# A change to a kernel

A Trainium2 kernel in raw Bass for eight cores. Each change is traced through the code before it is run; then its result is given, and at the end why.

## The inputs

From the reference program:

~~~python
kernel_name = 'mk_seq_preln_d1_jaxref_2048_9ac964'
def setup_inputs(seed: int = 0):
    np.random.seed(seed)
    _w = jnp.asarray
    def _L0_attn_setup():
        import jax, jax.numpy as jnp
        import numpy as np
        D_MODEL = 2048
        N_HEADS = 16
        N_KV_HEADS = 4
        HEAD_DIM = D_MODEL // N_HEADS
        ROPE_BASE = 10000.0
        def _rope_tables(T, head_dim):
            half = head_dim // 2
            theta = 1.0 / ROPE_BASE ** (jnp.arange(half, dtype=jnp.float32) / half)
            m = jnp.arange(T, dtype=jnp.float32)
            freqs = jnp.outer(m, theta)
            return (jnp.cos(freqs), jnp.sin(freqs))
        def _apply_rope(x, cos, sin):
            half = x.shape[-1] // 2
            x1, x2 = (x[..., :half], x[..., half:])
            cos = cos[None, None, :, :]
            sin = sin[None, None, :, :]
            return jnp.concatenate([x1 * cos - x2 * sin, x1 * sin + x2 * cos], axis=-1)
        key = jax.random.key(seed)
        ks = jax.random.split(key, 5)
        B, T = (4, 2048)
        x = jax.random.normal(ks[0], (B, T, D_MODEL), dtype=jnp.float32)
        Wq = jax.random.normal(ks[1], (D_MODEL, N_HEADS * HEAD_DIM), dtype=jnp.float32) * 0.02
        Wk = jax.random.normal(ks[2], (D_MODEL, N_KV_HEADS * HEAD_DIM), dtype=jnp.float32) * 0.02
        Wv = jax.random.normal(ks[3], (D_MODEL, N_KV_HEADS * HEAD_DIM), dtype=jnp.float32) * 0.02
        Wo = jax.random.normal(ks[4], (N_HEADS * HEAD_DIM, D_MODEL), dtype=jnp.float32) * (0.02 / np.sqrt(2.0))
        return {'x': x, 'Wq': Wq, 'Wk': Wk, 'Wv': Wv, 'Wo': Wo}
    _L0_attn_in = _L0_attn_setup()
    def _L0_ffn_setup():
        import jax, jax.numpy as jnp
        import numpy as np
        TOP_K = 8
        NEG_INF = -1000000000.0
        key = jax.random.key(seed)
        ks = jax.random.split(key, 6)
        B, S, H, I, E, G, GS = (1, 2048, 2048, 1408, 64, 8, 8)
        sc = 0.02
        return {'hidden_states': jax.random.normal(ks[0], (B, S, H), jnp.float32), 'gate_w': jax.random.normal(ks[1], (E, H), jnp.float32) * sc, 'mask_up_w': jax.random.normal(ks[2], (G, H, GS), jnp.float32) * sc, 'gate_proj_w': jax.random.normal(ks[3], (G, I, H), jnp.float32) * sc, 'up_proj_w': jax.random.normal(ks[4], (G, I, H), jnp.float32) * sc, 'down_proj_w': jax.random.normal(ks[5], (G, H, I), jnp.float32) * sc, 'inv_map': jnp.arange(G * GS, dtype=jnp.int64).reshape(G, GS)}
    _L0_ffn_in = _L0_ffn_setup()
    _d = {
        "L0_attn_x": _L0_attn_in["x"],
        "L0_attn_Wq": _L0_attn_in["Wq"],
        "L0_attn_Wk": _L0_attn_in["Wk"],
        "L0_attn_Wv": _L0_attn_in["Wv"],
        "L0_attn_Wo": _L0_attn_in["Wo"],
        "L0_ffn_gate_w": _L0_ffn_in["gate_w"],
        "L0_ffn_mask_up_w": _L0_ffn_in["mask_up_w"],
        "L0_ffn_gate_proj_w": _L0_ffn_in["gate_proj_w"],
        "L0_ffn_up_proj_w": _L0_ffn_in["up_proj_w"],
        "L0_ffn_down_proj_w": _L0_ffn_in["down_proj_w"],
        "L0_ffn_inv_map": _L0_ffn_in["inv_map"],
    }
    _x0 = _d["L0_attn_x"]
    _d["L0_attn_x"] = jax.random.normal(jax.random.fold_in(jax.random.key(seed), 1), (4, 2048, 2048), dtype=_x0.dtype)
    del _x0
    return _d
~~~

## The kernel

This version passes the check below. Parts that the changes do not touch are left out, as marked.

~~~python
import numpy as np
import ml_dtypes
import concourse.bass as bass
import concourse.mybir as mybir
from concourse.bass_utils import run_bass_kernel_spmd
try:
    from concourse import compiler_utils as _cu
    _flags = _cu.get_compiler_flags()
    _nf = [f.replace("--enable-ldw-opt=false", "--enable-ldw-opt=true")
           for f in _flags]
    if _nf != _flags:
        _cu.set_compiler_flags(_nf)
except Exception:
    pass
F32 = mybir.dt.float32
BF16 = mybir.dt.bfloat16
I32 = mybir.dt.int32
AF = mybir.ActivationFunctionType
ALU = mybir.AluOpType
AX = mybir.AxisListType
BF = ml_dtypes.bfloat16
B, T, D = 4, 2048, 2048
NH, NKV, HD = 16, 4, 128
G, I, E, GS = 8, 1408, 64, 8
NI = 11
OWN, TOWN = 8, 1024
C_SCALE = float(1.0 / np.sqrt(128.0))
EPS = 1e-5
_SLOPES = 2.0 ** (-8.0 * np.arange(1, NH + 1) / NH)
HEADS = [15, 5, 14, 4, 13, 3, 12, 2, 11, 1, 10, 6, 9, 7, 8, 0]
# ... lines 31 to 42 left out
def _keys_at(tile, dd):
    kb, d, nd, m0, m1 = tile
    return range(m0, min(m1, 8 - d - dd))
def _f32(a):
    return np.ascontiguousarray(a, dtype=np.float32)
def stage_host(inputs):
# ... lines 49 to 54 left out
    for g in range(8):
        gmask[:, (g % 4) * 8:(g % 4 + 1) * 8, g] = 1.0
    gmask = gmask.reshape(128, 8)
    wgu = np.empty((G, NI, 128, 2, 16, 128), np.float32)
    for k, name in enumerate(("L0_ffn_gate_proj_w", "L0_ffn_up_proj_w")):
        wgu[:, :, :, k] = _f32(inputs[name]).reshape(G, NI, 128, 16, 128).transpose(0, 1, 4, 3, 2)
    wdn = _f32(_f32(inputs["L0_ffn_down_proj_w"]).reshape(G, 4, 512, NI, 128).transpose(0, 1, 4, 3, 2))
    shared = {
        "Wq": _f32(_f32(inputs["L0_attn_Wq"]).reshape(16, 128, 16, 128).transpose(2, 1, 0, 3)),
# ... lines 64 to 104 left out
HEAD_TILES = [_key_tiles(h) for h in HEADS]
# ... lines 106 to 108 left out
NT = T0[-1]
TILES = [(i, tile) for i in range(NH) for tile in HEAD_TILES[i]]
EXPS = [0]
for _i, _tile in TILES:
    EXPS.append(EXPS[-1] + sum(1 for dd in range(_tile[2]) if len(_keys_at(_tile, dd))))
AV_FIRST = {}
# ... lines 115 to 118 left out
NQT = 4
def _q_parts_until():
    marks = [(T0[i] - 3, 8 * (i + 1)) for i in range(1, NH)]
    until, at = [], 8.0
    for t in range(NT):
        rates = [(need - at) / (m - t + 1) for m, need in marks if m >= t]
        at = min(at + max(rates + [0.0]), 8.0 * min(TILES[t][0] + NQT, NH))
        until.append(int(at + 0.999))
    return until
Q_UNTIL = _q_parts_until()
def _ot_after():
    after, nxt = {}, 0
    for t in range(NT + 2):
        parts = Q_UNTIL[min(t, NT - 1)]
        if nxt < NH and t >= T0[nxt + 1] + 3 and parts % 4 == 0:
            after[t] = nxt
            nxt += 1
    return after, nxt
OT_AT, OT_TAIL = _ot_after()
OT_STEP = {i: t for t, i in OT_AT.items()}
OT_BEFORE = [sum(1 for t in OT_AT if Q_UNTIL[min(t, NT - 1)] <= k) for k in range(128)]
def build():
    nc = bass.Bass("TRN2", target_bir_lowering=False)
    dr = {}
    def din(name, shape, dtype):
        dr[name] = nc.dram_tensor(name, list(shape), dtype, kind="ExternalInput").ap()
    din("x_perm", (T, D), F32)
    din("Wq", (16, 128, 16, 128), F32)
    din("Wk", (4, 128, 16, 128), F32); din("Wv", (2, 128, 8, 512), F32)
    din("Wo", (4, 128, 16, 512), F32)
    din("gate_w", (E, D), F32); din("mutaT", (64, D), F32)
    din("wgu", (G, NI, 128, 2, 16, 128), F32); din("wdn", (G, 4, 128, NI, 512), F32)
    din("inv_flat", (1, E), I32)
    din("IDN_F32", (128, 128), F32)
    din("ones_row", (1, 64), F32); din("iota64", (64, 1), F32)
    din("Sg8", (128, 8), F32)
    din("COS2_K", (128, T), F32); din("SIN2_K", (128, T), F32)
    din("alibi", (128, 256), F32); din("tri_neg", (128, 128), BF16)
    din("IDN_BF", (128, 128), BF16); din("oth0_valid", (128, 1), F32)
    out = nc.dram_tensor("out", [TOWN, D], F32, kind="ExternalOutput").ap()
    AR = nc.alloc_sbuf_tensor("AR", [128, 212352], mybir.dt.uint8)
    ARB = AR.ap().bitcast(BF16)
    ARF = AR.ap().bitcast(F32)
    def bfv(off_b, n):
        assert off_b % 2 == 0
        return ARB[:, off_b // 2: off_b // 2 + n]
    def f32v(off_b, n):
        assert off_b % 4 == 0
        return ARF[:, off_b // 4: off_b // 4 + n]
    XLN = bfv(0, 16 * 2048)
    PSB = [bfv(65536 + 2048 * k, 1024) for k in range(4)]
    QT = [bfv(73728 + 2048 * k, 1024) for k in range(NQT)]
    COS2K = f32v(81920, 2048); SIN2K = f32v(90112, 2048)
    OT = bfv(98304, 16 * 1024)
    KT = bfv(147456, 4 * 2048)
    VA = bfv(163840, 16 * 4 * 130).rearrange("p (tt kv f) -> p tt kv f", kv=4, f=130)
    XL = [f32v(98304 + 8192 * k, 2048) for k in range(4)]
    XN = [bfv(131072 + 4096 * k, 2048) for k in range(2)]
    WV = [bfv(139264, 8 * 512).rearrange("p (hh f) -> p hh f", f=512),
          bfv(192512, 8 * 512).rearrange("p (hh f) -> p hh f", f=512)]
    WK = bfv(65536, 4 * 2048).rearrange("p (kv hh f) -> p kv hh f", hh=16, f=128)
    QCOS = f32v(180480, 512); QSIN = f32v(182528, 512)
    ON = [bfv(184576 + 2048 * k, 1024).rearrange("p (j f) -> p j f", f=128) for k in range(2)]
    RAW = bfv(188672, 1024)
    WSL = [bfv(200704, 2048), bfv(192512, 2048)]
    X1 = f32v(0, 8 * 2048).rearrange("p (tt d) -> p tt d", d=2048)
    XLN2 = bfv(65536, 16 * 1024).rearrange("p (hh t) -> p hh t", t=1024)
    WO = [bfv(131072 + 16384 * k, 16 * 512).rearrange("p (dh n) -> p dh n", n=512) for k in range(2)]
    XT = f32v(163840, 2048).rearrange("p (hh t) -> p hh t", t=128)
    GWRAW = f32v(163840, 2048)
    LGT = f32v(172032, 128)
    LG = [f32v(175872 + 512 * k, 128) for k in range(2)]
    EP = [f32v(172544 + 256 * k, 64) for k in range(2)]
    EJ = f32v(173056, 64)
    WU = [f32v(173312 + 256 * k, 64) for k in range(2)]
# ... lines 194 to 196 left out
    MX = f32v(175104, 64)
    RST = f32v(175360, 128)
    XNF = f32v(180224, 2048)
    XB = [f32v(188416 + 2048 * k, 512) for k in range(4)]
    GWT2 = f32v(196608, 2048).rearrange("p (hh e) -> p hh e", e=128)
    XG = bfv(98304, 16 * 1024)
    APR = bfv(131072, NI * 1024)
    GU = [bfv(153600 + 8192 * k, 4096).rearrange("p (w hh q) -> p w hh q", w=2, q=128) for k in range(3)]
    DN = [bfv(178176 + 11264 * k, NI * 512).rearrange("p (it n) -> p it n", n=512) for k in range(2)]
    MUTA = bfv(200704, 2048)
    co = 204800
    def cst(nbytes):
        nonlocal co
        o = co
        co += (nbytes + 63) & ~63
        return o
    alibi_off = cst(4096)
    SOFTT = bfv(alibi_off, 2048).rearrange("p (u t) -> p u t", t=1024)
    ALIBI = f32v(alibi_off, 256)
    TRI = bfv(alibi_off + 1024, 128)
    IDNB = bfv(alibi_off + 1280, 128)
    OTH0 = f32v(alibi_off + 1536, 1)
    RS = [f32v(alibi_off + 1600 + 64 * k, 8) for k in range(2)]
    softg_off = co
    SOFTG = bfv(softg_off, 1024)
    cst(256)
    IDNF = f32v(cst(512), 128)
    ONESROW = f32v(cst(256), 64)
    PID = f32v(cst(512), 128)
    INVF = f32v(cst(256), 64)
    BST = f32v(cst(768), 192)
# ... lines 228 to 230 left out
    SCR = f32v(cst(256), 64)
    WS = f32v(cst(256), 64)
    assert co <= 212352, co
    PS = [nc.alloc_psum_tensor(f"PS{k}", [128, 1024], F32).ap() for k in range(4)]
    def scr(col):
        return SCR[:, col:col + 1]
    def mv1(tt, k):
        return scr(2 * (tt % 4) + k)
    def rstd1(tt):
        return scr(8 + tt % 4)
    def nmr1(tt):
        return scr(12 + tt % 4)
    def nmean1(tt):
        return scr(16 + tt % 4)
# ... lines 245 to 248 left out
    BANK = [PS[k // 2][:, (k % 2) * 512:(k % 2) * 512 + 512] for k in range(8)]
    SETA = (PS[0], PS[1])
    SETB = (PS[2], PS[3])
    XBANK = [PS[0].bitcast(BF16)[:, 1024 * k:1024 * k + 1024] for k in range(2)]
    QBANK = BANK[7]
    QBANK_BF = PS[3].bitcast(BF16)[:, 1024:2048]
    def sem(name):
        return nc.alloc_semaphore(name)
# ... lines 257 to 261 left out
    id_ld = sem("id_ld"); tab_ld = [sem(f"tab_ld{k}") for k in range(4)]
    wq_ld = [sem("wq_ld0"), sem("wq_ld1")]
    wo_ld = [sem("wo_ld0"), sem("wo_ld1")]
    gu_ld = [sem(f"gu_ld{k}") for k in range(3)]
    dn_ld = [sem("dn_ld0"), sem("dn_ld1")]
    out_st = sem("out_st")
    x_stat = sem("x_stat"); x_mv = sem("x_mv"); x_neg = sem("x_neg")
# ... lines 269 to 282 left out
    xln2_done = sem("xln2_done")
# ... lines 284 to 288 left out
    softt_done = sem("softt_done")
    softg_done = sem("softg_done"); xg_mm = sem("xg_mm"); xg_done = sem("xg_done")
    gu_mm = sem("gu_mm"); sil_done = sem("sil_done"); apr_done = sem("apr_done")
    down_mm = sem("down_mm"); y_add = sem("y_add")
    CONSTS = [(OTH0, dr["oth0_valid"]), (IDNF, dr["IDN_F32"]),
              (ONESROW[0:1, :], dr["ones_row"]),
              (ALIBI, dr["alibi"]), (TRI, dr["tri_neg"]),
              (IOTA64[0:64, :], dr["iota64"]),
              (SG8, dr["Sg8"])]
    NCONST = 16 * len(CONSTS)
    def sync_program(sy):
        sy.dma_start(out=IDNB, in_=dr["IDN_BF"]).then_inc(id_ld, 16)
        for tt in range(16):
            if tt >= 4:
                sy.wait_ge(x_normed, tt - 3)
            sy.dma_start(out=XL[tt % 4], in_=x_r[tt]).then_inc(x_ld[tt % 4], 16)
            if tt == 3:
                for dst, src in CONSTS:
                    sy.dma_start(out=dst, in_=src).then_inc(const_ld, 16)
            if tt % 3 == 1 and tt >= 4:
                c = tt // 3 - 1
                cols = slice(512 * c, 512 * c + 512)
                sy.dma_start(out=COS2K[:, cols], in_=dr["COS2_K"][:, cols]).then_inc(tab_ld[c], 16)
                sy.dma_start(out=SIN2K[:, cols], in_=dr["SIN2_K"][:, cols]).then_inc(tab_ld[c], 16)
        sy.wait_ge(o_norm, 3 * NH)
        sy.dma_start(out=GWRAW[0:64, :], in_=dr["gate_w"]).then_inc(gw_ld, 16)
        sy.wait_ge(o_tposed, NH)
        for w in range(32):
            dc, tt = w // 8, w % 8
            if w >= 4:
                sy.wait_ge(x1_add, w - 3)
            sy.dma_start(out=XB[w % 4], in_=x_c[tt, dc]).then_inc(xb_ld[w % 4], 16)
        for m in range(32):
            hc, tt = m // 8, m % 8
            sy.wait_ge(y_add, (G - 1) * 32 + m + 1)
            sy.dma_start(out=o_r[tt][:, hc * 512:(hc + 1) * 512],
                         in_=X1[:, tt, hc * 512:(hc + 1) * 512]).then_inc(out_st, 16)
        sy.wait_ge(out_st, 32 * 16)
    def gpsimd_program(gp):
        gp.wait_ge(x_ld[2], 16)
        for k in range(2):
            gp.dma_start(out=WV[k], in_=dr["Wv"][k]).then_inc(wv_ld, 16)
        for kv in range(4):
            if kv == 0:
# ... lines 333 to 336 left out
        gp.dma_start(out=INVF[0:1, 0:64], in_=dr["inv_flat"]).then_inc(inv_ld, 16)
        gp.wait_ge(x_ld[3], 48)
        for i in range(NH):
            if i == 1:
                gp.wait_ge(v_mm, 16)
            elif i >= 2:
                gp.wait_ge(q_mm, 2 * (i - 1))
            gp.dma_start(out=WSL[i % 2].rearrange("p (hh q) -> p hh q", q=128),
                         in_=dr["Wq"][HEADS[i]]).then_inc(wq_ld[i % 2], 16)
        for dc in range(4):
            if dc == 1:
                gp.wait_ge(sc_done, NT)
            elif dc >= 2:
                gp.wait_ge(wo_mm, 8 * (dc - 1))
            gp.dma_start(out=WO[dc % 2], in_=dr["Wo"][dc]).then_inc(wo_ld[dc % 2], 16)
        def fetch_gate_up(n):
            gp.dma_start(out=GU[n % 3], in_=dr["wgu"][n // NI, n % NI]).then_inc(gu_ld[n % 3], 16)
        def fetch_down(m):
            gp.dma_start(out=DN[m % 2], in_=dr["wdn"][m // 4, m % 4]).then_inc(dn_ld[m % 2], 16)
        def fetch_mask_up(half):
            for r in range(4):
                gp.dma_start(out=MUTA[32 * r:32 * r + 32, :],
                             in_=dr["mutaT"][32 * half:32 * half + 32, :]).then_inc(muta_ld, 16)
        gp.wait_ge(wo_mm, 32)
        fetch_gate_up(0)
        gp.wait_ge(lg_mm, 8)
        gp.wait_ge(xln2_done, 8)
        fetch_mask_up(0)
        fetch_gate_up(1)
        fetch_down(0)
        fetch_down(1)
        gp.wait_ge(softt_done, 8)
        gp.wait_ge(ws_done, 8)
        fetch_gate_up(2)
        for g in range(G):
            for i in range(NI):
                n = g * NI + i
                if n == 3 * NI:
                    gp.wait_ge(xg_mm, 32)
                    fetch_mask_up(1)
                if n + 3 < G * NI:
                    gp.wait_ge(gu_mm, n + 1)
                    fetch_gate_up(n + 3)
            for hc in range(4):
                m = 4 * g + hc
                if m + 2 < 4 * G:
                    gp.wait_ge(down_mm, 8 * (m + 1))
                    fetch_down(m + 2)
    def tensor_program(te):
        te.wait_ge(id_ld, 16)
        def x_transpose(tt):
            te.wait_ge(x_normed, tt + 1)
            for half in range(2):
                n = 2 * tt + half
                if n >= 2:
                    te.wait_ge(xln_done, n - 1)
                for j in range(8):
                    hh = 8 * half + j
                    ins = nc.tensor.transpose(XBANK[half][:, j * 128:(j + 1) * 128],
                                              XN[tt % 2][:, hh * 128:(hh + 1) * 128], IDNB)
                ins.then_inc(x_tposed, 1)
        def v_tile(tt):
            te.wait_ge(xln_done, 2 * tt + 2)
            if tt == 0:
                te.wait_ge(wv_ld, 32)
            if tt >= 2:
                te.wait_ge(v_done, tt - 1)
            for hh in range(16):
                ins = nc.tensor.matmul(BANK[2 + tt % 2], XLN[:, hh * 2048 + tt * 128:hh * 2048 + tt * 128 + 128],
                                       WV[hh // 8][:, hh % 8, :], start=(hh == 0), stop=(hh == 15))
            ins.then_inc(v_mm, 1)
# ... lines 408 to 475 left out
        def turn_output(i):
            te.wait_ge(o_norm, 3 * (i + 1))
            nq = 2 * NH if i >= OT_TAIL else Q_UNTIL[min(OT_STEP[i], NT - 1)] // 4
            te.wait_ge(q_raw, nq)
            if i >= 1:
                te.wait_ge(ot_done, i)
            for j in range(8):
                ins = nc.tensor.transpose(QBANK_BF[:, j * 128:(j + 1) * 128], ON[i % 2][:, j, :], IDNB)
            ins.then_inc(o_tposed, 1)
# ... lines 485 to 553 left out
        def router(tt):
            te.wait_ge(xt_done, 4 * tt + 4)
            if tt >= 1:
                te.wait_ge(lgt_done, tt)
            for hh in range(16):
                ins = nc.tensor.matmul(BANK[5][:, 0:128], GWT2[:, hh, :], XT[:, hh, :],
                                       start=(hh == 0), stop=(hh == 15))
            ins.then_inc(lg_mm, 1)
        def router_transpose(tt):
            te.wait_ge(lgt_done, tt + 1)
            if tt >= 1:
                te.wait_ge(lg_done, tt)
            nc.tensor.transpose(BANK[6][:, 0:128], LGT, IDNF).then_inc(lg_tposed, 1)
        def soft_transpose(tt):
            te.wait_ge(soft_done, 2 * tt + 2)
            if tt >= 1:
                te.wait_ge(softt_done, tt)
            for u in range(2):
                ins = nc.tensor.matmul(BANK[7][:, u * 128:u * 128 + 128],
                                       SOFT4[:, 128 * u:128 * u + 128], IDNF, is_transpose=True, start=(u == 0), stop=True, skip_group_check=True)
            ins.then_inc(soft_tposed, 1)
# ... lines 575 to 578 left out
        for tt in range(8):
# ... lines 580 to 596 left out
        def xg_pair(g, p):
            n = g * 8 + p
            if p == 0:
                te.wait_ge(softg_done, g + 1)
                if g % 4 == 0:
                    te.wait_ge(muta_ld, 64 * (g // 4 + 1))
            if n >= 1:
                te.wait_ge(xg_done, 2 * n)
            for r in range(4):
                hh, tc = 2 * p + r // 2, r % 2
                ins = nc.tensor.matmul(BANK[r + 4 if g == 0 else r], MUTA[32 * r:32 * r + 32, hh * 128:(hh + 1) * 128],
                                       SOFTG[32 * r:32 * r + 32, tc * 512:(tc + 1) * 512], start=True, stop=True)
            ins.then_inc(xg_mm, 1)
        xg_pair(0, 0)
        for g in range(G):
            for i in range(NI):
                n = g * NI + i
                psG, psU = SETA if i % 2 == 0 else SETB
                te.wait_ge(gu_ld[n % 3], 16 * (n // 3 + 1))
                if i >= 2:
                    te.wait_ge(apr_done, n - 1)
                elif i == 0 and g >= 1:
                    te.wait_ge(xg_done, 16 * (g + 1))
                elif i == 1 and g >= 1:
                    te.wait_ge(y_add, 32 * g)
                for hh in range(16):
                    if n == 0 and hh % 2 == 0:
                        if hh < 14:
                            xg_pair(0, hh // 2 + 1)
                        else:
                            te.wait_ge(xg_done, 16)
                    for w, ps in ((0, psG), (1, psU)):
                        for tc in range(2):
                            ins = nc.tensor.matmul(
                                ps[:, tc * 512:(tc + 1) * 512], GU[n % 3][:, w, hh, :],
                                XG[:, hh * 1024 + tc * 512: hh * 1024 + tc * 512 + 512],
                                start=(hh == 0), stop=(hh == 15))
                ins.then_inc(gu_mm, 1)
            for hc in range(4):
                m = 4 * g + hc
                te.wait_ge(dn_ld[m % 2], 16 * (m // 2 + 1))
                for tt in range(8):
# ... lines 639 to 641 left out
                        te.wait_ge(y_add, t - 3)
                    for it in range(NI):
                        if k == 0 and it == 0:
                            te.wait_ge(apr_done, g * NI + NI - 1)
                        elif k == 0 and it == NI - 1:
                            te.wait_ge(apr_done, g * NI + NI)
                        ins = nc.tensor.matmul(
                            BANK[4 + k % 4], APR[:, it * 1024 + tt * 128: it * 1024 + tt * 128 + 128],
                            DN[m % 2][:, it, :], start=(it == 0), stop=(it == NI - 1))
                    ins.then_inc(down_mm, 1)
                    if g + 1 < G and k % 4 == 0:
                        xg_pair(g + 1, k // 4)
    def vector_program(ve):
        ve.memset(scr(62), EPS)
        ve.memset(VA[:, :, :, 128:130], 1.0).then_inc(v_ones, 1)
# ... lines 657 to 705 left out
        ve.tensor_scalar(out=VA[:, 8, :, :], in0=VA[:, 8, :, :], scalar1=OTH0, scalar2=None,
                         op0=ALU.mult).then_inc(v_ready, 1)
        def q_raw_copy(n):
            c = n % 2
            ve.wait_ge(q_mm, n + 1)
            if n >= 2:
                ve.wait_ge(q_cos, n - 1)
                ve.wait_ge(q_sin, 2 * n - 2)
            else:
                ve.wait_ge(k_cos, 15 + n)
                ve.wait_ge(k_sin, 30 + 2 * n)
            ve.tensor_copy(out=RAW[:, c * 512:c * 512 + 512], in_=QBANK).then_inc(q_raw, 1)
# ... lines 718 to 766 left out
        ve.tensor_copy(out=PID[0:64, 0:64], in_=IDNF[0:64, 0:64]).then_inc(pid_done, 1)
        def mv(tt, k):
            return RST[:, 2 * tt + k:2 * tt + k + 1]
        def rst(k, tt):
            return RST[:, 16 + 8 * k + tt:16 + 8 * k + tt + 1]
        def wo_tile(w):
            dc, tt = w // 8, w % 8
            dst = X1[:, tt, dc * 512:(dc + 1) * 512]
            ve.wait_ge(wo_mm, w + 1)
            ve.wait_ge(xb_ld[w % 4], 16 * (w // 4 + 1))
            ve.tensor_tensor(out=dst, in0=BANK[w % 3], in1=XB[w % 4], op=ALU.add).then_inc(x1_add, 1)
            ve.wait_ge(x1_add, w + 1)
            ve.bn_stats(out=BST[:, 24 * tt + 6 * dc:24 * tt + 6 * dc + 6], in_=dst).then_inc(x1_st, 1)
        def ln2_aggr(tt):
            ve.wait_ge(x1_st, 24 + tt + 1)
            ve.bn_aggr(out=RST[:, 2 * tt:2 * tt + 2], in_=BST[:, 24 * tt:24 * tt + 24]).then_inc(x1_mv, 1)
        def ln2_nmr_op(tt):
            ve.wait_ge(ln2_rstd, tt + 1)
            ve.tensor_scalar(out=rst(1, tt), in0=mv(tt, 0), scalar1=rst(0, tt), scalar2=-1.0,
                             op0=ALU.mult, op1=ALU.mult).then_inc(ln2_nmr, 1)
        def xt_evict(tt):
            for q in range(4):
                ve.wait_ge(xn_tposed, 4 * tt + q + 1)
                if tt >= 1 and q == 0:
                    ve.wait_ge(lg_mm, tt)
                    ve.wait_ge(xln2_done, tt)
                elif tt == 0 and q == 0:
                    ve.wait_ge(gw_mm, 4)
                ve.tensor_copy(out=XT[:, 4 * q:4 * q + 4, :],
                               in_=BANK[3 + q % 2].rearrange("p (a b) -> p a b", b=128)).then_inc(xt_done, 1)
        def lgt_evict(tt):
            ve.wait_ge(lg_mm, tt + 1)
            if tt >= 1:
                ve.wait_ge(lg_tposed, tt)
            ve.tensor_copy(out=LGT, in_=BANK[5][:, 0:128]).then_inc(lgt_done, 1)
# ... lines 802 to 854 left out
        def softt_evict(tt):
            ve.wait_ge(soft_tposed, tt + 1)
            ve.tensor_copy(out=SOFTT[:, :, tt * 128:(tt + 1) * 128],
                           in_=BANK[7][:, 0:256].rearrange("p (u t) -> p u t", t=128)).then_inc(softt_done, 1)
# ... lines 859 to 864 left out
        for tt in range(8):
# ... lines 866 to 890 left out
        def softg(g):
            if g >= 1:
                ve.wait_ge(xg_mm, g * 8)
            else:
                ve.wait_ge(softt_done, 8)
            ve.tensor_scalar(out=SOFTG, in0=SOFTT[:, g // 4, :], scalar1=SG8[:, g:g + 1],
                             scalar2=None, op0=ALU.mult).then_inc(softg_done, 1)
        def xg_pair(g, p):
            ve.wait_ge(xg_mm, g * 8 + p + 1)
            if g == 0 and p == 0:
                ve.wait_ge(xln2_done, 8)
            for hh in (2 * p, 2 * p + 1):
                ve.tensor_tensor(out=XG[:, hh * 1024:(hh + 1) * 1024], in0=(SETA if g else SETB)[hh % 2], in1=XLN2[:, hh, :],
                                 op=ALU.add).then_inc(xg_done, 1)
        softg(0)
        for p in range(8):
            xg_pair(0, p)
        ve.wait_ge(ws_done, 8)
        for g in range(G):
            for i in range(NI):
                n = g * NI + i
                psU = (SETA if i % 2 == 0 else SETB)[1]
                cols = slice(i * 1024, (i + 1) * 1024)
                ve.wait_ge(sil_done, n + 1)
                ve.tensor_tensor(out=APR[:, cols], in0=psU, in1=APR[:, cols],
                                 op=ALU.mult).then_inc(apr_done, 1)
                if i == 5 and g + 1 < G:
                    softg(g + 1)
            for hc in range(4):
                for tt in range(8):
                    k = 8 * hc + tt
                    t = 32 * g + k
                    dst = X1[:, tt, hc * 512:(hc + 1) * 512]
                    ve.wait_ge(down_mm, t + 1)
                    if g >= 1:
                        ve.wait_ge(y_add, t - 31)
                    ve.scalar_tensor_tensor(out=dst, in0=BANK[4 + k % 4], scalar=WS[:, 8 * tt + g:8 * tt + g + 1],
                                            in1=dst, op0=ALU.mult, op1=ALU.add).then_inc(y_add, 1)
                    if g + 1 < G and k % 4 == 0:
                        xg_pair(g + 1, k // 4)
    def scalar_program(se):
        def x_rstd(tt):
            se.wait_ge(x_mv, tt + 1)
            if tt >= 4:
                se.wait_ge(x_normed, tt - 3)
                se.wait_ge(ln_nmr, tt - 3)
            se.activation(rstd1(tt), mv1(tt, 1), AF.Ln, bias=scr(62)).then_inc(ln_ln, 1)
            se.wait_ge(ln_ln, tt + 1)
            se.activation(rstd1(tt), rstd1(tt), AF.Exp, scale=-0.5).then_inc(ln_rstd, 1)
            se.wait_ge(ln_rstd, tt + 1)
            se.wait_ge(x_neg, tt + 1)
            se.activation(nmr1(tt), nmean1(tt), AF.Identity, scale=rstd1(tt)).then_inc(ln_nmr, 1)
        def x_normalise(tt):
            se.wait_ge(ln_nmr, tt + 1)
            if tt >= 2:
                se.wait_ge(x_tposed, 2 * tt - 2)
            se.activation(XN[tt % 2], XL[tt % 4], AF.Identity, bias=nmr1(tt),
                          scale=rstd1(tt)).then_inc(x_normed, 1)
        def xln_evict(tt):
            for half in range(2):
                se.wait_ge(x_tposed, 2 * tt + half + 1)
                se.copy(out=XLN3[:, half * 8:half * 8 + 8, tt * 128:(tt + 1) * 128],
                        in_=XBANK[half].rearrange("p (a b) -> p a b", b=128)).then_inc(xln_done, 1)
        def v_evict(tt):
            se.wait_ge(v_mm, tt + 1)
            se.copy(out=VA[:, tt, :, 0:128],
                    in_=BANK[2 + tt % 2].rearrange("p (kv f) -> p kv f", f=128)).then_inc(v_done, 1)
# ... lines 958 to 970 left out
        def output_turned(i):
            se.wait_ge(o_tposed, i + 1)
            se.copy(out=OT[:, HEADS[i] * 1024:(HEADS[i] + 1) * 1024], in_=QBANK_BF).then_inc(ot_done, 1)
# ... lines 974 to 994 left out
        def rst(k, tt):
            return RST[:, 16 + 8 * k + tt:16 + 8 * k + tt + 1]
        def mv(tt, k):
            return RST[:, 2 * tt + k:2 * tt + k + 1]
# ... lines 999 to 1002 left out
        def ln2(tt):
            se.wait_ge(x1_mv, tt + 1)
            se.activation(rst(0, tt), mv(tt, 1), AF.Ln, bias=scr(62)).then_inc(ln2_ln, 1)
            se.wait_ge(ln2_ln, tt + 1)
            se.activation(rst(0, tt), rst(0, tt), AF.Exp, scale=-0.5).then_inc(ln2_rstd, 1)
            se.wait_ge(ln2_nmr, tt + 1)
            if tt >= 1:
                se.wait_ge(xn_tposed, 4 * tt)
            se.activation(XNF, X1[:, tt, :], AF.Identity, bias=rst(1, tt),
                          scale=rst(0, tt)).then_inc(xn_done, 1)
        def xln2(tt):
            se.wait_ge(xt_done, 4 * tt + 4)
            se.copy(out=XLN2[:, :, tt * 128:(tt + 1) * 128], in_=XT).then_inc(xln2_done, 1)
        def router_exp(tt):
            lg = LG[tt % 2]
            se.wait_ge(rt_neg, tt + 1)
            if tt >= 1:
                se.wait_ge(rt_sum, tt)
            se.activation(EJ, lg[:, 0:64], AF.Exp, bias=rst(2, tt), accum_out=rst(3, tt)).then_inc(rt_sum, 1)
            if tt >= 2:
                se.wait_ge(rt_wu, tt - 1)
            se.activation(EP[tt % 2], lg[:, 64:128], AF.Exp, bias=rst(2, tt)).then_inc(rt_exp, 1)
        def router_exp2(tt):
            se.wait_ge(rt_wu, tt + 1)
            se.wait_ge(rt_rs, tt + 1)
            if tt >= 2:
                se.wait_ge(rt_n2, tt - 1)
            se.activation(E2[tt % 2], WU[tt % 2], AF.Exp, scale=rst(4, tt)).then_inc(rt_e2, 1)
        for tt in range(8):
# ... lines 1032 to 1038 left out
        for tt in (6, 7):
            router_exp(tt)
            router_exp2(tt)
        for n in range(G * NI):
            i = n % NI
            psG = (SETA if i % 2 == 0 else SETB)[0]
            cols = slice(i * 1024, (i + 1) * 1024)
            se.wait_ge(gu_mm, n + 1)
            if n >= NI and i == 0:
                se.wait_ge(down_mm, 32 * (n // NI))
            se.activation(APR[:, cols], psG, AF.Silu).then_inc(sil_done, 1)
    with nc.Block() as blk:
        @blk.sync
        def _(sy):
            sync_program(sy)
        @blk.gpsimd
        def _(gp):
            gpsimd_program(gp)
        @blk.tensor
        def _(te):
            tensor_program(te)
        @blk.vector
        def _(ve):
            vector_program(ve)
        @blk.scalar
        def _(se):
            scalar_program(se)
# ... lines 1066 to 1083 left out
~~~

## The check

Each version is built for the chip and then run in the instruction-level simulator with its race detector on. The run must end, and the outputs must be finite and agree with the reference within bounds. A version can fail by a data race, a semaphore race, a deadlock, NaN or inf, wrong values, a read of memory that it has not written, or a refusal by the build. The simulator fills memory that was never written with NaN and refuses most reads of bytes that still belong to an earlier tile.

## Change 1, to the kernel above

~~~diff
--- before.py
+++ after.py
@@ -24,6 +24,7 @@
 G, I, E, GS = 8, 1408, 64, 8
 NI = 11
 OWN, TOWN = 8, 1024
+NCL = 2
 C_SCALE = float(1.0 / np.sqrt(128.0))
 EPS = 1e-5
 _SLOPES = 2.0 ** (-8.0 * np.arange(1, NH + 1) / NH)
@@ -55,9 +56,12 @@
     for g in range(8):
         gmask[:, (g % 4) * 8:(g % 4 + 1) * 8, g] = 1.0
     gmask = gmask.reshape(128, 8)
-    wgu = np.empty((G, NI, 128, 2, 16, 128), np.float32)
+    wgu = np.empty((G, NI, 2, 128, 2, 8, 128), np.float32)
     for k, name in enumerate(("L0_ffn_gate_proj_w", "L0_ffn_up_proj_w")):
-        wgu[:, :, :, k] = _f32(inputs[name]).reshape(G, NI, 128, 16, 128).transpose(0, 1, 4, 3, 2)
+        w = _f32(inputs[name]).reshape(G, NI, 128, 2, 8, 128).transpose(0, 1, 5, 3, 4, 2)
+        wgu[:, :, k, :, 0] = w[:, :, :, k]
+        wgu[:, :, 1 - k, :, 1] = w[:, :, :, 1 - k]
+    wgu = wgu.reshape(G, NI, 2, 128, 2, 1024)
     wdn = _f32(_f32(inputs["L0_ffn_down_proj_w"]).reshape(G, 4, 512, NI, 128).transpose(0, 1, 4, 3, 2))
     shared = {
         "Wq": _f32(_f32(inputs["L0_attn_Wq"]).reshape(16, 128, 16, 128).transpose(2, 1, 0, 3)),
@@ -147,7 +151,7 @@
     din("Wk", (4, 128, 16, 128), F32); din("Wv", (2, 128, 8, 512), F32)
     din("Wo", (4, 128, 16, 512), F32)
     din("gate_w", (E, D), F32); din("mutaT", (64, D), F32)
-    din("wgu", (G, NI, 128, 2, 16, 128), F32); din("wdn", (G, 4, 128, NI, 512), F32)
+    din("wgu", (G, NI, 2, 128, 2, 1024), F32); din("wdn", (G, 4, 128, NI, 512), F32)
     din("inv_flat", (1, E), I32)
     din("IDN_F32", (128, 128), F32)
     din("ones_row", (1, 64), F32); din("iota64", (64, 1), F32)
@@ -155,6 +159,7 @@
     din("COS2_K", (128, T), F32); din("SIN2_K", (128, T), F32)
     din("alibi", (128, 256), F32); din("tri_neg", (128, 128), BF16)
     din("IDN_BF", (128, 128), BF16); din("oth0_valid", (128, 1), F32)
+    xs = nc.dram_tensor("xs", [16, 128, TOWN], BF16, kind="Internal").ap()
     out = nc.dram_tensor("out", [TOWN, D], F32, kind="ExternalOutput").ap()
     AR = nc.alloc_sbuf_tensor("AR", [128, 212352], mybir.dt.uint8)
     ARB = AR.ap().bitcast(BF16)
@@ -200,8 +205,16 @@
     XB = [f32v(188416 + 2048 * k, 512) for k in range(4)]
     GWT2 = f32v(196608, 2048).rearrange("p (hh e) -> p hh e", e=128)
     XG = bfv(98304, 16 * 1024)
-    APR = bfv(131072, NI * 1024)
-    GU = [bfv(153600 + 8192 * k, 4096).rearrange("p (w hh q) -> p w hh q", w=2, q=128) for k in range(3)]
+    XGB = XG.rearrange("p (hh tc n) -> p hh tc n", tc=2, n=512)
+    B11, B12, B21, B22 = XGB[:, 0:8, 0], XGB[:, 0:8, 1], XGB[:, 8:16, 0], XGB[:, 8:16, 1]
+    EB = [bfv(131072 + 8192 * k, 4096).rearrange("p (hh n) -> p hh n", n=512) for k in range(3)]
+    APR = bfv(65536, NI * 1024)
+    TM1, TM5, TW, TV = (f32v(88064 + 2048 * k, 512) for k in range(4))
+    XR = [bfv(88064 + 2048 * k, 1024) for k in range(4)]
+    GU = [bfv(155648 + 8192 * k, 4096).rearrange("p (hf b f) -> p hf b f", hf=2, b=2) for k in range(2)]
+    A11, A22 = [GU[k][:, 0, 0] for k in range(2)], [GU[k][:, 0, 1] for k in range(2)]
+    A12, A21 = [GU[k][:, 1, 0] for k in range(2)], [GU[k][:, 1, 1] for k in range(2)]
+    SP, SQ, SR = (bfv(172032 + 2048 * k, 1024) for k in range(3))
     DN = [bfv(178176 + 11264 * k, NI * 512).rearrange("p (it n) -> p it n", n=512) for k in range(2)]
     MUTA = bfv(200704, 2048)
     co = 204800
@@ -262,7 +275,8 @@
     id_ld = sem("id_ld"); tab_ld = [sem(f"tab_ld{k}") for k in range(4)]
     wq_ld = [sem("wq_ld0"), sem("wq_ld1")]
     wo_ld = [sem("wo_ld0"), sem("wo_ld1")]
-    gu_ld = [sem(f"gu_ld{k}") for k in range(3)]
+    gu_ld = [[sem(f"gu_ld{k}_{h}") for h in range(2)] for k in range(2)]
+    xs_st = sem("xs_st"); xr_ld = [sem(f"xr_ld{k}") for k in range(4)]
     dn_ld = [sem("dn_ld0"), sem("dn_ld1")]
     out_st = sem("out_st")
     x_stat = sem("x_stat"); x_mv = sem("x_mv"); x_neg = sem("x_neg")
@@ -290,6 +304,13 @@
     softg_done = sem("softg_done"); xg_mm = sem("xg_mm"); xg_done = sem("xg_done")
     gu_mm = sem("gu_mm"); sil_done = sem("sil_done"); apr_done = sem("apr_done")
     down_mm = sem("down_mm"); y_add = sem("y_add")
+    e_sum = sem("e_sum"); b21_dif = sem("b21_dif"); b12_dif = sem("b12_dif")
+    sp_sum = sem("sp_sum"); sq_sum = sem("sq_sum"); sr_sum = sem("sr_sum")
+    a12_dif = sem("a12_dif"); a21_dif = sem("a21_dif")
+    st_mm = sem("st_mm"); m5_out = sem("m5_out"); m1_out = sem("m1_out")
+    w_dif = sem("w_dif"); v_sum = sem("v_sum"); c11_sum = sem("c11_sum"); c22_sum = sem("c22_sum")
+    def apr_after(n):
+        return n + 1 if n < NCL else NCL + 2 * (n + 1 - NCL)
     CONSTS = [(OTH0, dr["oth0_valid"]), (IDNF, dr["IDN_F32"]),
               (ONESROW[0:1, :], dr["ones_row"]),
               (ALIBI, dr["alibi"]), (TRI, dr["tri_neg"]),
@@ -318,6 +339,18 @@
             if w >= 4:
                 sy.wait_ge(x1_add, w - 3)
             sy.dma_start(out=XB[w % 4], in_=x_c[tt, dc]).then_inc(xb_ld[w % 4], 16)
+        for tt in range(8):
+            sy.wait_ge(xln2_done, tt + 1)
+            sy.dma_start(out=xs.rearrange("hh p t -> p hh t")[:, :, tt * 128:(tt + 1) * 128],
+                         in_=XLN2[:, :, tt * 128:(tt + 1) * 128]).then_inc(xs_st, 16)
+        sy.wait_ge(xs_st, 16 * 8)
+        for g in range(1, G):
+            for j in range(16):
+                if j == 0:
+                    sy.wait_ge(apr_done, apr_after(g * NI - 1))
+                elif j >= 4:
+                    sy.wait_ge(xg_done, 16 * g + j - 3)
+                sy.dma_start(out=XR[j % 4], in_=xs[j // 2 + 8 * (j % 2)]).then_inc(xr_ld[j % 4], 16)
         for m in range(32):
             hc, tt = m // 8, m % 8
             sy.wait_ge(y_add, (G - 1) * 32 + m + 1)
@@ -349,8 +382,8 @@
             elif dc >= 2:
                 gp.wait_ge(wo_mm, 8 * (dc - 1))
             gp.dma_start(out=WO[dc % 2], in_=dr["Wo"][dc]).then_inc(wo_ld[dc % 2], 16)
-        def fetch_gate_up(n):
-            gp.dma_start(out=GU[n % 3], in_=dr["wgu"][n // NI, n % NI]).then_inc(gu_ld[n % 3], 16)
+        def fetch_gate_up(n, h):
+            gp.dma_start(out=GU[n % 2][:, h], in_=dr["wgu"][n // NI, n % NI, h]).then_inc(gu_ld[n % 2][h], 16)
         def fetch_down(m):
             gp.dma_start(out=DN[m % 2], in_=dr["wdn"][m // 4, m % 4]).then_inc(dn_ld[m % 2], 16)
         def fetch_mask_up(half):
@@ -358,25 +391,31 @@
                 gp.dma_start(out=MUTA[32 * r:32 * r + 32, :],
                              in_=dr["mutaT"][32 * half:32 * half + 32, :]).then_inc(muta_ld, 16)
         gp.wait_ge(wo_mm, 32)
-        fetch_gate_up(0)
+        for h in range(2):
+            fetch_gate_up(0, h)
         gp.wait_ge(lg_mm, 8)
         gp.wait_ge(xln2_done, 8)
         fetch_mask_up(0)
-        fetch_gate_up(1)
+        for h in range(2):
+            fetch_gate_up(1, h)
         fetch_down(0)
         fetch_down(1)
-        gp.wait_ge(softt_done, 8)
-        gp.wait_ge(ws_done, 8)
-        fetch_gate_up(2)
         for g in range(G):
             for i in range(NI):
                 n = g * NI + i
                 if n == 3 * NI:
                     gp.wait_ge(xg_mm, 32)
                     fetch_mask_up(1)
-                if n + 3 < G * NI:
+                if n < NCL:
                     gp.wait_ge(gu_mm, n + 1)
-                    fetch_gate_up(n + 3)
+                    for h in range(2):
+                        fetch_gate_up(n + 2, h)
+                elif n + 2 < G * NI:
+                    gp.wait_ge(a21_dif, n - NCL + 1)
+                    gp.wait_ge(st_mm, 7 * (n - NCL) + 4)
+                    fetch_gate_up(n + 2, 0)
+                    gp.wait_ge(st_mm, 7 * (n - NCL) + 7)
+                    fetch_gate_up(n + 2, 1)
             for hc in range(4):
                 m = 4 * g + hc
                 if m + 2 < 4 * G:
@@ -603,35 +642,71 @@
             if n >= 1:
                 te.wait_ge(xg_done, 2 * n)
             for r in range(4):
-                hh, tc = 2 * p + r // 2, r % 2
+                hh, tc = p + 8 * (r // 2), r % 2
                 ins = nc.tensor.matmul(BANK[r + 4 if g == 0 else r], MUTA[32 * r:32 * r + 32, hh * 128:(hh + 1) * 128],
                                        SOFTG[32 * r:32 * r + 32, tc * 512:(tc + 1) * 512], start=True, stop=True)
             ins.then_inc(xg_mm, 1)
+        def plain_tile(n):
+            psG, psU = SETA if n % 2 == 0 else SETB
+            k = n % 2
+            for j, hh in enumerate([q // 2 + 8 * (q % 2) for q in range(16)]):
+                if n == 0 and j % 2 == 0:
+                    if j < 14:
+                        xg_pair(0, j // 2 + 1)
+                    else:
+                        te.wait_ge(xg_done, 16)
+                cols = slice((hh % 8) * 128, (hh % 8) * 128 + 128)
+                for ps, w in ((psG, (A11 if hh < 8 else A12)[k]), (psU, (A21 if hh < 8 else A22)[k])):
+                    for tc in range(2):
+                        ins = nc.tensor.matmul(ps[:, tc * 512:(tc + 1) * 512], w[:, cols], XGB[:, hh, tc],
+                                               start=(j == 0), stop=(j == 15))
+            ins.then_inc(gu_mm, 1)
+        def product(bank, w, x, first, need=None):
+            for hh in range(8):
+                if need is not None and hh % 2 == 0:
+                    te.wait_ge(need, hh // 2 + 1)
+                ins = nc.tensor.matmul(bank, w[:, hh * 128:(hh + 1) * 128], x[:, hh, :],
+                                       start=(first and hh == 0), stop=(hh == 7), skip_group_check=True)
+            ins.then_inc(st_mm, 1)
+        def seven_products(n):
+            u, k = n - NCL, n % 2
+            a, b, c, d = BANK[4 * (n % NI % 2):4 * (n % NI % 2) + 4]
+            te.wait_ge(sp_sum, u + 1)
+            product(c, SP, B22, True)
+            product(b, A22[k], B21, True, b21_dif if u == 0 else None)
+            te.wait_ge(sq_sum, u + 1)
+            if u == 0:
+                te.wait_ge(e_sum, 12)
+            product(a, SQ, EB[0], True)
+            te.wait_ge(m5_out, u + 1)
+            product(c, A11[k], B12, False, b12_dif if u == 0 else None)
+            te.wait_ge(sr_sum, u + 1)
+            te.wait_ge(w_dif, u + 1)
+            product(b, SR, B11, False)
+            te.wait_ge(a12_dif, u + 1)
+            te.wait_ge(m1_out, u + 1)
+            product(a, A12[k], EB[2], False)
+            te.wait_ge(a21_dif, u + 1)
+            product(d, A21[k], EB[1], True)
         xg_pair(0, 0)
         for g in range(G):
             for i in range(NI):
                 n = g * NI + i
-                psG, psU = SETA if i % 2 == 0 else SETB
-                te.wait_ge(gu_ld[n % 3], 16 * (n // 3 + 1))
+                for h in range(2):
+                    te.wait_ge(gu_ld[n % 2][h], 16 * (n // 2 + 1))
                 if i >= 2:
-                    te.wait_ge(apr_done, n - 1)
+                    te.wait_ge(apr_done, apr_after(n - 2))
                 elif i == 0 and g >= 1:
                     te.wait_ge(xg_done, 16 * (g + 1))
+                    te.wait_ge(e_sum, 12 * (g + 1))
+                    te.wait_ge(b21_dif, 4 * (g + 1))
+                    te.wait_ge(b12_dif, 4 * (g + 1))
                 elif i == 1 and g >= 1:
                     te.wait_ge(y_add, 32 * g)
-                for hh in range(16):
-                    if n == 0 and hh % 2 == 0:
-                        if hh < 14:
-                            xg_pair(0, hh // 2 + 1)
-                        else:
-                            te.wait_ge(xg_done, 16)
-                    for w, ps in ((0, psG), (1, psU)):
-                        for tc in range(2):
-                            ins = nc.tensor.matmul(
-                                ps[:, tc * 512:(tc + 1) * 512], GU[n % 3][:, w, hh, :],
-                                XG[:, hh * 1024 + tc * 512: hh * 1024 + tc * 512 + 512],
-                                start=(hh == 0), stop=(hh == 15))
-                ins.then_inc(gu_mm, 1)
+                if n < NCL:
+                    plain_tile(n)
+                else:
+                    seven_products(n)
             for hc in range(4):
                 m = 4 * g + hc
                 te.wait_ge(dn_ld[m % 2], 16 * (m // 2 + 1))
@@ -642,15 +717,15 @@
                         te.wait_ge(y_add, t - 3)
                     for it in range(NI):
                         if k == 0 and it == 0:
-                            te.wait_ge(apr_done, g * NI + NI - 1)
+                            te.wait_ge(apr_done, apr_after(g * NI + NI - 2))
                         elif k == 0 and it == NI - 1:
-                            te.wait_ge(apr_done, g * NI + NI)
+                            te.wait_ge(apr_done, apr_after(g * NI + NI - 1))
                         ins = nc.tensor.matmul(
                             BANK[4 + k % 4], APR[:, it * 1024 + tt * 128: it * 1024 + tt * 128 + 128],
                             DN[m % 2][:, it, :], start=(it == 0), stop=(it == NI - 1))
                     ins.then_inc(down_mm, 1)
-                    if g + 1 < G and k % 4 == 0:
-                        xg_pair(g + 1, k // 4)
+                    if g + 1 < G and k % 3 == 2 and k < 24:
+                        xg_pair(g + 1, k // 3)
     def vector_program(ve):
         ve.memset(scr(62), EPS)
         ve.memset(VA[:, :, :, 128:130], 1.0).then_inc(v_ones, 1)
@@ -899,21 +974,113 @@
             ve.wait_ge(xg_mm, g * 8 + p + 1)
             if g == 0 and p == 0:
                 ve.wait_ge(xln2_done, 8)
-            for hh in (2 * p, 2 * p + 1):
-                ve.tensor_tensor(out=XG[:, hh * 1024:(hh + 1) * 1024], in0=(SETA if g else SETB)[hh % 2], in1=XLN2[:, hh, :],
-                                 op=ALU.add).then_inc(xg_done, 1)
+            for r in range(2):
+                hh, j = p + 8 * r, 2 * p + r
+                if g >= 1:
+                    ve.wait_ge(xr_ld[j % 4], 16 * (4 * (g - 1) + j // 4 + 1))
+                ve.tensor_tensor(out=XG[:, hh * 1024:(hh + 1) * 1024], in0=(SETA if g else SETB)[r],
+                                 in1=XR[j % 4] if g else XLN2[:, hh, :], op=ALU.add).then_inc(xg_done, 1)
+        def token_sum(g, q, k):
+            x0, x1 = ((B11, B22), (B11, B12), (B21, B22))[k]
+            hs = slice(2 * q, 2 * q + 2)
+            ve.wait_ge(xg_done, 16 * g + 4 * q + 4)
+            ve.tensor_tensor(out=EB[k][:, hs], in0=x0[:, hs], in1=x1[:, hs], op=ALU.add).then_inc(e_sum, 1)
+        def b21_less_b11(g, q):
+            hs = slice(2 * q, 2 * q + 2)
+            ve.wait_ge(e_sum, 12 * g + 3 * q + 3)
+            ve.tensor_tensor(out=B21[:, hs], in0=B21[:, hs], in1=B11[:, hs], op=ALU.subtract).then_inc(b21_dif, 1)
+        def b12_less_b22(g, q):
+            hs = slice(2 * q, 2 * q + 2)
+            ve.wait_ge(e_sum, 12 * g + 3 * q + 3)
+            ve.tensor_tensor(out=B12[:, hs], in0=B12[:, hs], in1=B22[:, hs], op=ALU.subtract).then_inc(b12_dif, 1)
+        def weights_landed(n):
+            for h in range(2):
+                ve.wait_ge(gu_ld[n % 2][h], 16 * (n // 2 + 1))
+        def sum_p(n):
+            u = n - NCL
+            weights_landed(n)
+            if u >= 1:
+                ve.wait_ge(st_mm, 7 * (u - 1) + 1)
+            ve.tensor_tensor(out=SP, in0=A11[n % 2], in1=A12[n % 2], op=ALU.add).then_inc(sp_sum, 1)
+        def sum_q(n):
+            u = n - NCL
+            if u >= 1:
+                ve.wait_ge(st_mm, 7 * (u - 1) + 3)
+            ve.tensor_tensor(out=SQ, in0=A11[n % 2], in1=A22[n % 2], op=ALU.add).then_inc(sq_sum, 1)
+        def sum_r(n):
+            u = n - NCL
+            if u >= 1:
+                ve.wait_ge(st_mm, 7 * (u - 1) + 5)
+            ve.tensor_tensor(out=SR, in0=A21[n % 2], in1=A22[n % 2], op=ALU.add).then_inc(sr_sum, 1)
+        def a12_less_a22(n):
+            ve.wait_ge(sp_sum, n - NCL + 1)
+            ve.tensor_tensor(out=A12[n % 2], in0=A12[n % 2], in1=A22[n % 2], op=ALU.subtract).then_inc(a12_dif, 1)
+        def a21_less_a11(n):
+            ve.wait_ge(sr_sum, n - NCL + 1)
+            ve.tensor_tensor(out=A21[n % 2], in0=A21[n % 2], in1=A11[n % 2], op=ALU.subtract).then_inc(a21_dif, 1)
+        def plain_up(n):
+            cols = slice(n * 1024, (n + 1) * 1024)
+            ve.wait_ge(sil_done, n + 1)
+            ve.tensor_tensor(out=APR[:, cols], in0=(SETA if n % 2 == 0 else SETB)[1], in1=APR[:, cols],
+                             op=ALU.mult).then_inc(apr_done, 1)
+        def gate_up_tile(n):
+            u, i = n - NCL, n % NI
+            a, b, c, d = BANK[4 * (i % 2):4 * (i % 2) + 4]
+            nxt = n + 1 < G * NI
+            sum_r(n)
+            a21_less_a11(n)
+            ve.wait_ge(st_mm, 7 * u + 2)
+            ve.wait_ge(m5_out, u + 1)
+            ve.tensor_tensor(out=TW, in0=b, in1=TM5, op=ALU.subtract).then_inc(w_dif, 1)
+            ve.wait_ge(w_dif, u + 1)
+            ve.wait_ge(m1_out, u + 1)
+            if u >= 1:
+                ve.wait_ge(apr_done, apr_after(n - 1))
+            ve.tensor_tensor(out=TV, in0=TM1, in1=TW, op=ALU.add).then_inc(v_sum, 1)
+            if nxt:
+                sum_p(n + 1)
+            ve.wait_ge(st_mm, 7 * u + 4)
+            ve.wait_ge(v_sum, 3 * u + 1)
+            ve.tensor_tensor(out=TV, in0=c, in1=TV, op=ALU.add).then_inc(v_sum, 1)
+            if nxt:
+                sum_q(n + 1)
+            ve.wait_ge(st_mm, 7 * u + 5)
+            ve.wait_ge(v_sum, 3 * u + 2)
+            ve.tensor_tensor(out=TV, in0=TV, in1=b, op=ALU.subtract).then_inc(v_sum, 1)
+            if nxt:
+                a12_less_a22(n + 1)
+            ve.wait_ge(st_mm, 7 * u + 6)
+            ve.tensor_tensor(out=TW, in0=a, in1=TW, op=ALU.add).then_inc(c11_sum, 1)
+            t1, t2 = slice(i * 1024, i * 1024 + 512), slice(i * 1024 + 512, (i + 1) * 1024)
+            ve.wait_ge(sil_done, NCL + 2 * u + 2)
+            ve.tensor_tensor(out=APR[:, t1], in0=b, in1=APR[:, t1], op=ALU.mult).then_inc(apr_done, 1)
+            ve.wait_ge(st_mm, 7 * u + 7)
+            ve.wait_ge(v_sum, 3 * u + 3)
+            ve.tensor_tensor(out=TV, in0=d, in1=TV, op=ALU.add).then_inc(c22_sum, 1)
+            ve.wait_ge(c22_sum, u + 1)
+            ve.tensor_tensor(out=APR[:, t2], in0=TV, in1=APR[:, t2], op=ALU.mult).then_inc(apr_done, 1)
         softg(0)
         for p in range(8):
             xg_pair(0, p)
+        for q in range(4):
+            for k in range(3):
+                token_sum(0, q, k)
+        plain_up(0)
+        sum_p(NCL)
+        sum_q(NCL)
+        a12_less_a22(NCL)
+        ve.wait_ge(gu_mm, NCL)
+        for q in range(4):
+            b21_less_b11(0, q)
+        plain_up(1)
+        for q in range(4):
+            b12_less_b22(0, q)
         ve.wait_ge(ws_done, 8)
         for g in range(G):
             for i in range(NI):
                 n = g * NI + i
-                psU = (SETA if i % 2 == 0 else SETB)[1]
-                cols = slice(i * 1024, (i + 1) * 1024)
-                ve.wait_ge(sil_done, n + 1)
-                ve.tensor_tensor(out=APR[:, cols], in0=psU, in1=APR[:, cols],
-                                 op=ALU.mult).then_inc(apr_done, 1)
+                if n >= NCL:
+                    gate_up_tile(n)
                 if i == 5 and g + 1 < G:
                     softg(g + 1)
             for hc in range(4):
@@ -926,8 +1093,17 @@
                         ve.wait_ge(y_add, t - 31)
                     ve.scalar_tensor_tensor(out=dst, in0=BANK[4 + k % 4], scalar=WS[:, 8 * tt + g:8 * tt + g + 1],
                                             in1=dst, op0=ALU.mult, op1=ALU.add).then_inc(y_add, 1)
-                    if g + 1 < G and k % 4 == 0:
-                        xg_pair(g + 1, k // 4)
+                    if g + 1 < G:
+                        if k % 3 == 2 and k < 24:
+                            xg_pair(g + 1, k // 3)
+                        q = (k - 6) // 6
+                        if k >= 6 and k % 6 == 0 and q < 4:
+                            token_sum(g + 1, q, 0)
+                            token_sum(g + 1, q, 1)
+                            token_sum(g + 1, q, 2)
+                        if k >= 6 and k % 6 == 1 and q < 4:
+                            b21_less_b11(g + 1, q)
+                            b12_less_b22(g + 1, q)
     def scalar_program(se):
         def x_rstd(tt):
             se.wait_ge(x_mv, tt + 1)
@@ -1039,14 +1215,27 @@
         for tt in (6, 7):
             router_exp(tt)
             router_exp2(tt)
-        for n in range(G * NI):
-            i = n % NI
-            psG = (SETA if i % 2 == 0 else SETB)[0]
-            cols = slice(i * 1024, (i + 1) * 1024)
+        se.wait_ge(xs_st, 16 * 8)
+        for n in range(NCL):
             se.wait_ge(gu_mm, n + 1)
-            if n >= NI and i == 0:
-                se.wait_ge(down_mm, 32 * (n // NI))
-            se.activation(APR[:, cols], psG, AF.Silu).then_inc(sil_done, 1)
+            se.activation(APR[:, n * 1024:(n + 1) * 1024], (SETA if n % 2 == 0 else SETB)[0], AF.Silu).then_inc(sil_done, 1)
+        for n in range(NCL, G * NI):
+            g, i, u = n // NI, n % NI, n - NCL
+            a, b, c, d = BANK[4 * (i % 2):4 * (i % 2) + 4]
+            se.wait_ge(st_mm, 7 * u + 1)
+            if u >= 1:
+                se.wait_ge(w_dif, u)
+            se.copy(out=TM5, in_=c).then_inc(m5_out, 1)
+            se.wait_ge(st_mm, 7 * u + 3)
+            if u >= 1:
+                se.wait_ge(v_sum, 3 * u - 2)
+            se.copy(out=TM1, in_=a).then_inc(m1_out, 1)
+            if g >= 1 and i == 0:
+                se.wait_ge(down_mm, 32 * g)
+            se.wait_ge(st_mm, 7 * u + 4)
+            se.activation(APR[:, i * 1024 + 512:(i + 1) * 1024], c, AF.Silu).then_inc(sil_done, 1)
+            se.wait_ge(c11_sum, u + 1)
+            se.activation(APR[:, i * 1024:i * 1024 + 512], TW, AF.Silu).then_inc(sil_done, 1)
     with nc.Block() as blk:
         @blk.sync
         def _(sy):
~~~

### Trace

1. The diff in order.
 - `stage_host`: `wgu` becomes (G, NI, 2, 128, 2, 8, 128), filled by two slices per projection, then flattened to 1024.
 - `build` adds DRAM `xs`, splits XG into `B11..B22`, and adds `EB` (131072..155648).
 - APR moves to 65536..88064. TM1/TM5/TW/TV and `XR` share 88064..96256.
 - `GU` becomes two slots (155648..172032). `SP/SQ/SR` take 172032..178176.
 - New semaphores are added, with `apr_after`.
 - Sync spills XLN2 to `xs` and reloads rows into XR.
 - Gpsimd fetches weight halves.
 - Tensor gets `plain_tile` for n<2 and `seven_products` otherwise. xg pairs now take hh = p, p+8 every third k.
 - Vector gets sums, differences and `gate_up_tile`.
 - Scalar gets plain Silu, then copies to TM5/TM1 and two Silus per tile.

2. Is the staged weight block the one each view names? `w` is `reshape(G, NI, 128, 2, 8, 128).transpose(0, 1, 5, 3, 4, 2)`, so its axes are (G, NI, d, half of D, hh, f), and `w[:, :, :, k]` picks half k of D.
 - Gate, k=0: `wgu[:, :, k, :, 0] = w[:, :, :, k]` puts gate-low at (h0, b0). `wgu[:, :, 1 - k, :, 1] = w[:, :, :, 1 - k]` puts gate-high at (h1, b1).
 - Up, k=1: up-high goes to (h1, b0), up-low to (h0, b1).
 - All four blocks are filled, so no uninitialised `np.empty` bytes remain.

3. The device side: `fetch_gate_up(n, h)` copies `wgu[g, i, h]`, [128, 2, 1024], to `GU[n % 2][:, h]`, so indices carry over. `A11, A22` are `[:, 0, 0]`, `[:, 0, 1]`; `A12, A21` are `[:, 1, 0]`, `[:, 1, 1]`. Hence A11 = gate-low, A22 = up-low, A12 = up-high, A21 = gate-high.

4. What do the consumers need? `plain_tile` accumulates psG from `(A11 if hh < 8 else A12)`, so it sums gate-low·x-low + up-high·x-high. psU takes A21 for hh<8 and A22 above, so it sums gate-high·x-low + up-low·x-high. Scalar applies Silu to psG and vector multiplies by psU. The right result needs A12 = gate-high, A21 = up-low and A22 = up-high. Three of the four blocks are misplaced. Every tile is affected, from n=0.

5. Could the seven products assume another placement? The products are (A11+A12)B22, A22(B21−B11), (A11+A22)(B11+B22), A11(B12−B22), (A21+A22)B11, (A12−A22)(B21+B22) and (A21−A11)(B11+B12). Bank c gives A11·B12+A12·B22. Bank b gives A21·B11+A22·B21. TW and TV finish as C11 and C22. Thus row 1 is Silu'd as gate and row 2 is up, as in `plain_tile`. The algebra is right, and step 4's mismatch stands for n=2..87 too.

6. Does anything fail before the comparison? First, overlap of APR with XLN2. The first Silu writes 65536, XLN2 row 0. Scalar has waited for `xs_st` 128, the full count of eight stores, and `gu_mm` 1; tensor reached that only after `xg_done` 16. Both XLN2 readers are finished.

7. XR against the temporaries: loads for g start at `apr_done` = `apr_after(g*NI-1)`, 20 for g=1. That follows the last TV read, and TW's reader is covered by vector's `sil_done` wait. For j=4 the wait is `xg_done` 16g+1, which frees slot 0. Slot counts are 16, 32, 48, 64 for g=1. The next TM5 write follows `st_mm`, itself after `xg_done` 16(g+1). These accesses are ordered.

8. GU refill: half 0 waits for `a21_dif` and `st_mm` 7u+4. A11's last product is the fourth and A22's is the second, and vector's sums precede `a21_dif`. Half 1 waits for 7u+7. For n=2, tile 4 goes into slot 0 after 4 and 7. `sum_p(n + 1)` needs weights fetched after tile n−1, already complete, so there is no cycle. At a group end, tiles 11 and 12 are requested at n=9 and 10, before the down fetches block.

9. SP/SQ/SR lie over LGT, EP, EJ, WU, RST and LG, and the first `sum_p(2)` precedes vector's `ws_done` wait. Vector has passed `softt_done` 8, downstream of `soft_done`, and needs `gu_ld[0][*]` 32, which follows `gu_mm` 1. The router weight lines and the E2/SOFT4 offsets are left out, so the rest of this overlap cannot be decided from print.

10. Temporaries across tiles: TM5 waits for `w_dif` u and TM1 for `v_sum` 3u−2 = 3(u−1)+1, which is the reading instruction. At u=1 both are 1. Tensor reopens c after `m5_out`, b after `w_dif`, a after `m1_out`. Within a group bank sets alternate, with `apr_after(n - 2)` before reuse.

11. Is bank c read by two engines at once? After `st_mm` 7u+4 vector runs `in0=c` into TV and scalar runs `activation(..., c, AF.Silu)`, and nothing orders the two. The Trainium skill's PSUM page says ScalarE and VectorE reads of one bank × quadrant collide even read against read. Both are reads, so no bytes are contended by a write, but a checker that models bank conflicts could report it. This remains a real possible fault, dependent on overlap.

12. In-place differences: `b21_less_b11(0, q)` waits for `gu_mm` 2, so plain tiles see the original B21. For g≥1, token sums at k=6, 12, 18, 24 follow pair 2q+1 at k=6q+5, and each difference waits for `e_sum` 12g+3q+3. Tensor waits for 12, 4 and 4 per group. For g=0 the waits go by hh//2+1. No deadlock appears.

13. Legality: the weight DMA casts F32 to BF16 on the gpsimd queue, which the Trainium skill's DMA page allows. `xs` is BF16 both ways. Vector instructions here take at most one PSUM input. SBUF views end within the old 212352 bytes.

14. Weighing: the misplacement in steps 2 to 5 is certain on every schedule and gives finite numbers. Every hidden activation mixes gate and up weights, an error of the size of the expert output. The read-read meeting on bank c is the rival and depends on overlap and on the checker. Forecast: the run ends and the comparison with the reference fails.

Verdict before the run: it gives wrong values (chance of passing: 4 in 100).

### Result

The version failed with a data race.

~~~text
PsumBankConflict: PSUM bank conflict (core 0): DVE READ(PS1) and the earlier Activation READ(PS1) both use PSUM bank 2, partitions 0-31, and nothing orders them: the earlier instruction is Activation instruction #499 and engine DVE is only synchronized with Activation instructions through #498.
Prior Instruction I-22005 : ACT Activation out=[dt.bfloat16@AR_set+35328:[[106176, 128], [1, 512]]] in=[dt.float32@PS1_set:[[1024, 128], [1, 512]], 0, 1, 0] func=ActivationFunctionType.Silu  update:S[sil_done]++1
Current Instruction I-16713 : DVE TensorTensor out=[dt.float32@AR_set+23552:[[53088, 128], [1, 512]]] in=[dt.float32@PS1_set:[[1024, 128], [1, 512]], dt.float32@AR_set+23552:[[53088, 128], [1, 512]]] op=AluOpType.add  update:S[v_sum]++1
~~~

## Trying a fix

Step 11 found it: Activation #499 is tile 2's Silu of `c` (bank 2), DVE's `v_sum` add its unordered reader. Vector must wait for `sil_done` `NCL + 2u + 1`; scalar never needs that add there. Step 4's misplaced `wgu` blocks are mended too.

~~~diff
--- before.py
+++ after.py
@@ -60,6 +60,6 @@
     for k, name in enumerate(("L0_ffn_gate_proj_w", "L0_ffn_up_proj_w")):
         w = _f32(inputs[name]).reshape(G, NI, 128, 2, 8, 128).transpose(0, 1, 5, 3, 4, 2)
-        wgu[:, :, k, :, 0] = w[:, :, :, k]
-        wgu[:, :, 1 - k, :, 1] = w[:, :, :, 1 - k]
+        wgu[:, :, k, :, k] = w[:, :, :, 0]
+        wgu[:, :, 1 - k, :, k] = w[:, :, :, 1]
     wgu = wgu.reshape(G, NI, 2, 128, 2, 1024)
     wdn = _f32(_f32(inputs["L0_ffn_down_proj_w"]).reshape(G, 4, 512, NI, 128).transpose(0, 1, 4, 3, 2))
@@ -1042,4 +1042,5 @@
             ve.wait_ge(st_mm, 7 * u + 4)
             ve.wait_ge(v_sum, 3 * u + 1)
+            ve.wait_ge(sil_done, NCL + 2 * u + 1)
             ve.tensor_tensor(out=TV, in0=c, in1=TV, op=ALU.add).then_inc(v_sum, 1)
             if nxt:
~~~

Before tile u scalar has added NCL + 2u to `sil_done`; its Silu of `c` adds the next one and needs only `st_mm`, `m1_out` and the group's `down_mm`, so no cycle forms. The blocks now give A11 gate-low, A12 gate-high, A21 up-low and A22 up-high. What remains is the overlap of SP, SQ and SR with router buffers whose lines are partly left out, and bf16 rounding of the sums. Chance of passing: 84 in 100.

The patched version passed the check.

The pass confirms the ordered reads of c and, with both hunks in, correct values; neither hunk was run alone, nor was the patched version run on a chip. The patch cures the race, giving up the overlap of vector's add with that Silu, and keeps the seven products. The forecast's "needs only `st_mm`, `m1_out` and the group's `down_mm`" is false: `se.wait_ge(w_dif, u)` and `se.wait_ge(v_sum, 3 * u - 2)` stand ahead too for u ≥ 1, and so does the `c11_sum` wait of the tile before. All three wait on tile u−1's work, which vector issues before the new wait, so still no cycle forms.

## Why change 1 failed

Two engines must not access one PSUM bank and quadrant unordered, two reads included: the Trainium skill's PSUM page says so. Before the change scalar read `psG` and vector `psU`, in separate banks. On a chip, overlapping reads would do harm: that page measured wrong data and error 1004. Second rule: a staged block must land where the view that consumes it looks; the old `wgu` kept gate and up on one axis.

The trace in hindsight. Step 14 and the end of step 11 went wrong. Step 11 had the exact pair and the PSUM rule, then called it "dependent on overlap"; step 14 said that it "depends on overlap and on the checker" and ranked "the misplacement in steps 2 to 5" first as certain. Both assumed that an unordered pair counts only when the accesses overlap in time. The check names a race detector, which judges ordering; the two waits on the same `st_mm` value show none. The race also stopped the run at tile n = 2, before any output was compared.

Steps 2 to 5 stand on the code, and the patched version stages the blocks as step 4 asks. Wrong values were not seen in a run, since no run had the race mended and the blocks still misplaced.

Step 6 holds: tensor waits for `xg_done` 16 before the last hh pair of tile 0, and so before `gu_mm` 1. Step 11's "no bytes are contended by a write" does not weaken the conflict.

To carry over. When a change gives a PSUM bank a second reader on another engine, check that one reader waits for the other's completion; two waits on the same producer count leave them unordered, and the race detector reports that before values are compared.
